# A change to a kernel

A Trainium2 kernel in raw Bass. Each change is traced through the code before it is run; then its result is given, and at the end why.

## The inputs

From the reference program:

~~~python
kernel_name = 'mk_seq_postln_d1_jaxref_r8_4fed11'
~~~

The reference program's inputs, by name, type and shape:

~~~text
L0_attn_x: float32 [4, 512, 256]
L0_attn_W_in: float32 [256, 512]
L0_attn_conv_w: float32 [256, 256, 4]
L0_attn_conv_b: float32 [256]
L0_attn_W_x: float32 [256, 160]
L0_attn_W_dt: float32 [128, 256]
L0_attn_b_dt: float32 [256]
L0_attn_A_log: float32 [256, 16]
L0_attn_D: float32 [256]
L0_attn_W_out: float32 [256, 256]
L0_ffn_w_router: float32 [256]
L0_ffn_wq: float32 [256, 2048]
L0_ffn_bq: float32 [2048]
L0_ffn_wk: float32 [256, 1024]
L0_ffn_bk: float32 [1024]
L0_ffn_wv: float32 [256, 1024]
L0_ffn_bv: float32 [1024]
L0_ffn_wo: float32 [2048, 256]
L0_ffn_w_gate: float32 [256, 1024]
L0_ffn_w_up: float32 [256, 1024]
L0_ffn_w_down: float32 [1024, 256]
L0_ffn_ln1_w: float32 [256]
L0_ffn_ln2_w: float32 [256]
~~~

## The kernel

This version passes the check below. Parts that the changes do not touch are left out, as marked.

~~~python
from contextlib import ExitStack
import numpy as np
import concourse.bass as bass
from concourse import mybir
F32 = mybir.dt.float32
BF16 = mybir.dt.bfloat16
ALU = mybir.AluOpType
ACT = mybir.ActivationFunctionType
AX = mybir.AxisListType
P = 128
HEAD_DIM = 128
N_HEADS = 16
N_KV = 8
CAPACITY = 0.125
ROPE_THETA = 10000.0
LN_EPS = 1e-5
# ... lines 17 to 29 stand in the diff
        self.uses = [0] * 8
    def add(self, name, bank):
        self.at[name] = (bank, self.uses[bank])
        self.uses[bank] += 1
# ... lines 34 to 37 left out
def block_kernel(nc, x, W_in, conv_w, conv_b, W_x, W_dt, b_dt, A_log, D, W_out, w_router, wq, bq, wk, bk, wv, bv,
                 wo, w_gate, w_up, w_down, ln1_w, ln2_w, inv_freq, out):
    B, L, DM = x.shape
    DIN, NST = A_log.shape
    TAPS = conv_w.shape[2]
    DTR = W_dt.shape[0]
    FF = w_gate.shape[1]
    C = L // P
    KD = DM // P
    K = max(1, int(L * CAPACITY))
    S = B * K
    ST = S // P
    PAD = TAPS - 1
    NCOL = DM + 1
# ... lines 52 to 54 left out
    fills = Fills()
    rest = [0]
    def add_rest(name):
        fills.add(name, 6 + rest[0] % 2)
# ... lines 59 to 75 stand in the diff
            if b >= 1:
# ... lines 77 to 86 left out
    for j in range(HQK // 2):
# ... lines 88 to 100 stand in the diff
    for f in range(FC):
# ... lines 102 to 106 left out
    with ExitStack() as ctx:
        def sb(name, shape, dt=F32):
            return ctx.enter_context(nc.sbuf_tensor(name, shape, dt))
        def sem(name):
            return ctx.enter_context(nc.semaphore(name))
# ... lines 112 to 114 left out
        def at(name):
            return bank[fills.at[name][0]]
        def wait_free(pe, name):
            i, k = fills.at[name]
            if k:
                pe.wait_ge(drained[i], k)
        def fill_done(name, ins):
            ins.then_inc(filled[fills.at[name][0]], 1)
        def wait_filled(eng, name):
            i, k = fills.at[name]
            eng.wait_ge(filled[i], k + 1)
        def drain_done(name, ins):
            ins.then_inc(drained[fills.at[name][0]], 1)
        def wait_drained(eng, name):
            i, k = fills.at[name]
            eng.wait_ge(drained[i], k + 1)
        ident = sb("ident", [P, P])
        ident16 = sb("ident16", [P, P], BF16)
        ones = sb("ones", [P, P])
        before = sb("before", [P, P])
# ... lines 135 to 141 left out
        def parts(name, shapes):
            whole = sb(name, [P, sum(int(np.prod(s)) for s in shapes)])
            cut, a = [], 0
            for s in shapes:
                n = int(np.prod(s))
                ap = whole[:, a:a + n]
                if len(s) == 2:
                    ap = ap.rearrange("p (a b) -> p a b", a=s[0])
                elif len(s) == 3:
                    ap = ap.rearrange("p (a b c) -> p a b c", a=s[0], b=s[1])
                cut.append(ap)
# ... lines 153 to 161 stand in the diff
        NVEC = 5 * KD + N_HEADS + 2 * N_KV
        vec_rows = sb("vec_rows", [NVEC, P])
        vec = sb("vec", [P, NVEC])
        CB, BDT, DSK, LN1, LN2 = (i * KD for i in range(5))
# ... lines 166 to 169 left out
        router = sb("router", [P, DM])
# ... lines 171 to 184 stand in the diff
        y_rows = y_buf[:].rearrange("p (s c d) -> p s c d", s=2, c=C)
# ... lines 186 to 188 left out
        stats = sb("stats", [P, C, 6])
# ... lines 190 to 196 stand in the diff
        place = sb("place", [P, C])
        onehot = sb("onehot", [P, B // 2, C, 2 * K])
        sel = sb("sel", [P, ST, NCOL])
        cosT = sb("cosT", [P, S])
        sinT = sb("sinT", [P, S])
        ss = sb("ss", [P, ST])
        rrms = sb("rrms", [P, ST])
        top = sb("top", [P, N_HEADS, 2])
# ... lines 205 to 212 stand in the diff
        w_o = front_b[:, 0:N_HEADS * DM].rearrange("p (h n) -> p h n", h=N_HEADS)
# ... lines 214 to 217 left out
        oT = copies[1][0][:, 0:N_HEADS * S].rearrange("p (h s) -> p h s", h=N_HEADS)
# ... lines 219 to 226 stand in the diff
        h_rows = earlier_words[:, 0:ST * DM].rearrange("p (t d) -> p t d", t=ST)
        hT = earlier_words[:, ST * DM:].rearrange("p (k s) -> p k s", k=KD)
        in_x = [sem(f"in_x{i}") for i in range(2)]
        in_w = {n: sem(f"in_{n}") for n in ("w_in", "conv", "vec", "w_x", "w_dt", "w_out", "a", "router", "freq",
                                            "w_qk", "w_v", "w_o", "w_gu", "w_dn")}
        consts = sem("consts")
        conv_pad = sem("conv_pad")
        a_ready = sem("a_ready")
        tables = sem("tables")
        angles = sem("angles")
# ... lines 237 to 242 stand in the diff
        sp_one = sem("sp_one")
        sp_log = sem("sp_log")
# ... lines 245 to 250 stand in the diff
        var_ready = sem("var_ready")
# ... lines 252 to 276 left out
        def _(sp):
# ... lines 278 to 281 left out
            def load(name, dst, src):
                sp.dma_start(dst, src).then_inc(in_w[name], 16)
# ... lines 284 to 293 left out
            load("freq", freq[:], inv_freq.rearrange("(o n) -> o n", o=1).partition_broadcast(P))
# ... lines 295 to 305 stand in the diff
            load("w_v", w_v, wv.rearrange("(k p) n -> p k n", p=P))
# ... lines 307 to 312 stand in the diff
            for b in range(B):
                sp.wait_ge(out_ready, C * (b + 1))
                sp.dma_start(out[b].rearrange("(c p) d -> p c d", p=P), out_rows[:, b % 2]).then_inc(stored[b % 2], 16)
            for i in range(2):
                sp.wait_ge(stored[i], 16 * (B // 2))
        @block.tensor
        def _(pe):
# ... lines 320 to 378 stand in the diff
                if piece in ("yt0", "yt1"):
                    wait_drained(pe, ("hT", (b + 1) * NST - 1, 0))
                    wait_drained(pe, ("hT", (b + 1) * NST - 1, 1))
# ... lines 382 to 399 left out
                elif piece == "pf":
                    pe.wait_ge(chosen_ready, b + 1)
                    mm = pe.matmul(t[:, 0:C], before[:], chosen[:], start=True, stop=True)
                    for w in range(1, C):
                        mm = pe.matmul(t[:, w:C], ones[:], chosen[:, 0:C - w], start=False, stop=True,
# ... lines 405 to 431 stand in the diff
                    for i in range(2):
# ... lines 433 to 439 left out
            pe.wait_ge(in_w["conv"], 16)
            taps = conv_raw[:].rearrange("p o (i t) -> p o i t", t=TAPS)
            for k in range(TAPS):
                wait_free(pe, ("cw", k))
                for i in range(KD):
                    for o in range(KD):
# ... lines 446 to 458 stand in the diff
                        for piece in TAIL_AT.get(n, ()):
# ... lines 460 to 509 left out
            def turn_probs(h):
                name = ("pT", h)
# ... lines 512 to 518 stand in the diff
                kv = h // (N_HEADS // N_KV)
                wait_free(pe, name)
                wait_drained(pe, ("pT", h))
                if h == 0:
                    for v in range(4):
                        wait_drained(pe, ("v", v))
                pe.matmul(at(name)[:, 0:S], v_rows[:, 0, kv * P:(kv + 1) * P], probsT[:, h % 2, 0:S], start=True, stop=True)
                mm = pe.matmul(at(name)[:, P:S], v_rows[:, 1, kv * P:(kv + 1) * P], probsT[:, h % 2, S:S + P],
                               start=False, stop=True, skip_group_check=True)
                fill_done(name, mm)
            def project(h):
                wait_drained(pe, ("o", h))
                for p in range(ST):
                    if h == 0:
                        wait_free(pe, ("wo", p))
                    mm = pe.matmul(at(("wo", p))[:, 0:DM], oT[:, h, p * P:(p + 1) * P], w_o[:, h, :],
                                   start=(h == 0), stop=(h == N_HEADS - 1))
# ... lines 536 to 550 stand in the diff
            for f in range(FC):
                wait_free(pe, ("gu", f))
                for i in range(2):
                    col = i * FF + f * P
# ... lines 555 to 581 left out
        def _(act):
            seq = [0]
            def link(ins):
                seq[0] += 1
                ins.then_inc(act_seq, 1)
                act.wait_ge(act_seq, seq[0])
            def copy_out(name, dst, src=None, func=ACT.Copy, **kw):
                wait_filled(act, name)
                drain_done(name, act.activation(dst, at(name)[:] if src is None else src, func, **kw))
            def flat(ap):
                return ap.rearrange("p a b -> p (a b)")
            def front(b, piece):
                o = int(piece[-1]) if piece[-1].isdigit() else 0
                name = (piece, b)
# ... lines 596 to 626 stand in the diff
                    copy_out(name, pre[:, o, :], func=ACT.Identity, bias=vec[:, BDT + o:BDT + o + 1])
                elif piece == "sp":
# ... lines 629 to 642 stand in the diff
                    o = int(piece[-1])
                    if b >= 1:
                        act.wait_ge(x1_ready, b)
                    copy_out(name, flat(z[:, 2 * o:2 * o + 2, :]))
# ... lines 647 to 656 stand in the diff
                    u = KD * t + h
                    if n == 0 and h == 0:
# ... lines 659 to 666 stand in the diff
            link(act.activation(a_exp[:], a_exp[:], ACT.Exp))
            act.activation(a_neg[:], a_exp[:], ACT.Copy, scale=-1.0).then_inc(a_ready, 1)
# ... lines 669 to 682 stand in the diff
                make_decay(t)
# ... lines 684 to 689 stand in the diff
                        for piece in TAIL_AT.get(n, ()):
# ... lines 691 to 704 left out
            for j in range(HQK // 2):
# ... lines 706 to 715 left out
                drain_done(name, last)
# ... lines 717 to 735 stand in the diff
            rows_to_T("h2T", LN2)
            for f in range(FC):
# ... lines 738 to 740 left out
                act.activation(gate_s[:, f % 2, :], at(("gu", f))[:, 0:S], ACT.Silu).then_inc(gate_act, 1)
        @block.vector
        def _(dve):
            seq = [0]
            def link(ins):
                seq[0] += 1
                ins.then_inc(dve_seq, 1)
# ... lines 748 to 760 stand in the diff
                    name = ("hT", t, c // 2)
# ... lines 762 to 765 left out
                    if n == 0:
                        if b >= 2:
                            wait_filled(dve, ("yt1", b - 2))
# ... lines 769 to 771 left out
                        last = dve.scalar_tensor_tensor(out=y, in0=src, scalar=weight, in1=y, op0=ALU.mult, op1=ALU.add)
# ... lines 773 to 779 stand in the diff
            def tail(b, piece):
                o = int(piece[-1]) if piece[-1].isdigit() else 0
                name = (piece, b)
                if piece in ("yt0", "yt1"):
# ... lines 784 to 786 left out
                    ins = dve.scalar_tensor_tensor(out=gT[:, o, :], in0=uT[b % 2][:, o, :],
# ... lines 788 to 803 left out
                elif piece == "sb":
                    wait_filled(dve, name)
                    dve.wait_ge(x1_ready, b + 1)
                    for c in range(C):
# ... lines 808 to 810 left out
                        ins = dve.scalar_tensor_tensor(out=junk[:, 1, :], in0=at(name)[:], scalar=score,
# ... lines 812 to 839 left out
# ... lines 840 to 848 stand in the diff
# ... lines 849 to 885 left out
            for j in range(HQK // 2):
# ... lines 887 to 889 left out
                for src, tab in ((qk_raw, cosT), (qk_swap, sinT)):
                    part = src[:, j % 2]
# ... lines 892 to 908 stand in the diff
                    drain_done(("pT", h), dve.tensor_copy(probsT[:, h % 2, :], at(("pT", h))[:, 0:3 * P]))
            for p in range(ST):
                wait_filled(dve, ("wo", p))
                drain_done(("wo", p), dve.tensor_tensor(x_att[:, p, :], at(("wo", p))[:, 0:DM], sel[:, p, 0:DM], ALU.add))
# ... lines 913 to 919 left out
            for f in range(FC):
                dve.wait_ge(gate_act, f + 1)
                wait_filled(dve, ("gu", f))
                ins = dve.tensor_tensor(mT[:, f, :], gate_s[:, f % 2, :], at(("gu", f))[:, S:], ALU.mult)
# ... lines 924 to 951 left out
        def _(pool):
            seq = [0]
            def link(ins):
                seq[0] += 1
                ins.then_inc(pool_seq, 1)
                pool.wait_ge(pool_seq, seq[0])
# ... lines 958 to 966 left out
            for c in range(C):
                ins = pool.affine_select(earlier[:, c, :], earlier[:, c, :], [[-1, L]], ALU.is_gt, 0.0, base=P * c,
                                         channel_multiplier=1)
            const(ins)
            const(pool.iota(slot_no[:], [[1, K]], base=0, channel_multiplier=0, allow_small_or_imprecise_dtypes=True))
# ... lines 972 to 1009 stand in the diff
            def tail(b, piece):
                if piece in ("yt0", "yt1"):
                    o = int(piece[-1])
                    wait_drained(pool, (piece, b))
                    pool.wait_ge(silu_ready, b + 1)
                    pool.tensor_tensor(gT[:, o, :], gT[:, o, :], silu_r[b % 2][:, o, :], ALU.mult).then_inc(g_ready, 1)
# ... lines 1016 to 1040 left out
            def rms(count):
                pool.wait_ge(sel_stat, count)
                inv_sqrt(rrms[:], ss[:], RMS_EPS, 1.0 / DM).then_inc(sel_rstd, 1)
            rms(1)
            for j in range(HQK // 2):
                pool.wait_ge(rope_parts, 2 * (j + 1))
# ... lines 1047 to 1055 stand in the diff
                pool.wait_ge(out_var, b + 1)
# ... lines 1057 to 1078 left out
~~~

## The check

Each version is built for the chip and then run in the instruction-level simulator with its race detector on. The run must end, and the outputs must be finite and agree with the reference within bounds. A version can fail by a data race, a semaphore race, a deadlock, NaN or inf, wrong values, a read of memory that it has not written, or a refusal by the build. The simulator fills memory that was never written with NaN and refuses most reads of bytes that still belong to an earlier tile.

## Change 1, to the kernel above

~~~diff
--- before.py
+++ after.py
@@ -17,13 +17,14 @@
 RMS_EPS = 1e-6
 ROUND = 1.5 * 2.0**23
 TWO_PI = 2.0 * np.pi
+LAG_TURN, LAG_MIX, LAG_OUT = 2, 3, 4
 NEG = -1.0e38
-FRONT_AT = {0: ("xT0",), 1: ("xT1",), 2: ("xc0",), 3: ("xc1",), 4: ("r0", "r1"), 5: ("cv0",), 6: ("cv1",),
-            7: ("silu",), 8: ("dt", "bc"), 9: ("dl0", "dl1"), 10: ("sp",), 13: ("du0",), 14: ("du1",)}
+FRONT_AT = {0: ("xT0", "xT1"), 1: ("cv0a", "cv0b"), 2: ("cv0c", "cv0d"), 3: ("cv1a", "cv1b"), 4: ("cv1c", "cv1d"),
+            5: ("su",), 6: ("dt", "bc"), 7: ("cr", "dl0", "dl1"), 8: ("sp",), 9: ("rs",), 10: ("r0",), 11: ("r1", "sr")}
 FRONT = [x for n in sorted(FRONT_AT) for x in FRONT_AT[n]]
-TAIL_AT = {1: ("yt0",), 2: ("yt1",), 3: ("o0",), 4: ("o1",), 5: ("ln",), 8: ("sb",), 10: ("pf",), 12: ("ga",)}
+TAIL_AT = {1: ("yt0", "yt1"), 4: ("o0",), 6: ("o1",), 7: ("ln",), 10: ("sb",), 12: ("pf",), 13: ("ga", "cs")}
 TAIL = [x for n in sorted(TAIL_AT) for x in TAIL_AT[n]]
-NO_FILL = ("silu", "sp", "ln")
+NO_FILL = ("su", "sr", "sp", "rs", "ln")
 class Fills:
     def __init__(self):
         self.at = {}
@@ -59,17 +60,27 @@
         rest[0] += 1
     def add_pieces(b, pieces):
         for piece in pieces:
-            if piece not in NO_FILL:
+            if piece == "cs" and b % 2 == 0:
+                continue
+            if piece[:2] == "cv":
+                if piece[-1] == "a":
+                    fills.add((piece[:3], b), 1)
+            elif piece not in NO_FILL:
                 add_rest((piece, b))
     add_rest("vec")
     for k in range(TAPS):
         add_rest(("cw", k))
+    add_rest("wT")
+    for i in range(4):
+        add_rest(("vc", i))
     add_pieces(0, FRONT)
+    for t in range(2):
+        fills.add(("bb", t), 0)
     for b in range(B):
         for n in range(NST):
             t = b * NST + n
-            for h in range(KD):
-                fills.add(("bu", t, h), h)
+            if t + 2 < B * NST:
+                fills.add(("bb", t + 2), 0)
             if t >= 1:
                 for cp in range(2):
                     fills.add(("hT", t - 1, cp), 2 + 2 * ((t - 1) % 2) + cp)
@@ -88,13 +99,13 @@
         fills.add(("qk", j), 3 + j % 3)
     for v in range(4):
         fills.add(("v", v), 6 + v % 2)
-    for i in range(N_HEADS + 3):
+    for i in range(N_HEADS + LAG_OUT):
         if i < N_HEADS:
-            fills.add(("sc", i), i % 2)
-        if 1 <= i <= N_HEADS:
-            fills.add(("pT", i - 1), 2 + (i - 1) % 2)
-        if 2 <= i <= N_HEADS + 1:
-            fills.add(("o", i - 2), 4 + (i - 2) % 2)
+            fills.add(("sc", i), i % 3)
+        if 0 <= i - LAG_TURN < N_HEADS:
+            fills.add(("pT", i - LAG_TURN), 3 + (i - LAG_TURN) % 2)
+        if 0 <= i - LAG_MIX < N_HEADS:
+            fills.add(("o", i - LAG_MIX), 5)
     for p in range(ST):
         fills.add(("wo", p), 6 + p)
     fills.add("h2T", 0)
@@ -153,9 +164,10 @@
                 a += n
             return whole, cut
         conv_raw = sb("conv_raw", [P, KD, DIN * TAPS])
-        front_a, (conv_t, w_in_s, xT) = parts("front_a", [(TAPS, KD, DIN), (KD, 2 * DIN), (KD, L)])
+        front_a, (conv_t, w_in_s, w_inT, _) = parts("front_a", [(TAPS, KD, DIN), (KD, 2 * DIN), (KD, DM), (KD, DM)])
+        conv_x = conv_raw[:].rearrange("p a b -> p (a b)").rearrange("p (t k o) -> p t k o", t=TAPS, k=KD)
         front_b, (rT, pre, sp_e, sp_l, xsT) = parts("front_b", [(KD, L)] * 5)
-        front_c, (xcT, sp_w) = parts("front_c", [(KD, PAD + L), (KD, L)])
+        front_c, (xT, sp_w) = parts("front_c", [(KD, PAD + L), (KD, L)])
         w_x_s = sb("w_x_s", [P, KD, DTR + 2 * NST])
         w_dt_s = sb("w_dt_s", [P, DIN])
         w_out_s = sb("w_out_s", [P, KD, DM])
@@ -171,14 +183,22 @@
         freq = sb("freq", [P, HEAD_DIM // 2])
         cos_tab = sb("cos_tab", [P, C, HEAD_DIM])
         sin_tab = sb("sin_tab", [P, C, HEAD_DIM])
-        copies = [parts(f"copy{i}", [(KD, L)] * 4 + [(C, DM)] * 2) for i in range(2)]
-        silu_r, uT, resT, delta, du_rows, x_rows = ([copies[i][1][j] for i in range(2)] for j in range(6))
+        copies = [parts(f"copy{i}", [(KD, L)] * 5 + [(C, DM)]) for i in range(2)]
+        silu_r, uT, resT, delta, duT, x_rows = ([copies[i][1][j] for i in range(2)] for j in range(6))
         dtT = sb("dtT", [P, L])
         bc_rows = sb("bc_rows", [P, 2, C, 2 * NST])
-        NDA = 8
-        scan_in = sb("scan_in", [P, NDA * L + 2 * C * DM])
+        NDA = 6
+        scan_in = sb("scan_in", [P, NDA * L + 2 * KD * L + 2 * L])
         decay = scan_in[:, 0:NDA * L].rearrange("p (s l) -> p s l", s=NDA)
-        bu_rows = scan_in[:, NDA * L:].rearrange("p (s c d) -> p s c d", s=2, c=C)
+        bu = scan_in[:, NDA * L:(NDA + 2 * KD) * L].rearrange("p (s k l) -> p s k l", s=2, k=KD)
+        PIECE = 32
+        NPIECE = 2 * PIECE + NST
+        pieces = sb("pieces", [NPIECE, 2, L], BF16)
+        spread = sb("spread", [NPIECE, NST, P], BF16)
+        bcT = sb("bcT", [2 * NST, L])
+        rest1 = sb("rest1", [NST, L])
+        mid16 = sb("mid16", [NST, L], BF16)
+        b_wide = scan_in[:, (NDA + 2 * KD) * L:].rearrange("p (s l) -> p s l", s=2)
         state_buf = sb("state", [P, 4 * L])
         state = state_buf[:].rearrange("p (s l) -> p s l", s=4)
         y_buf = sb("y", [P, 2 * C * DM])
@@ -190,7 +210,7 @@
         mv = sb("mv", [P, C, 2])
         rstd = sb("rstd", [P, C])
         x1 = sb("x1", [P, B * C, NCOL])
-        junk = sb("junk", [P, 2, L])
+        junk = sb("junk", [P, 2, L], BF16)
         score_diag = sb("score_diag", [P, C, P])
         ranks = sb("ranks", [P, 2, C])
         chosen = sb("chosen", [P, C])
@@ -205,8 +225,6 @@
         bias = sb("bias", [P, N_HEADS, 2])
         sums = sb("sums", [P, N_HEADS, 2])
         rsum = sb("rsum", [P, N_HEADS, 2])
-        x_att = sb("x_att", [P, ST, DM])
-        gate_s = sb("gate_s", [P, 2, S])
         gate = sb("gate", [P, ST, 2])
         w_dn = conv_raw[:].rearrange("p a b -> p (a b)").rearrange("p (f n) -> p f n", f=FC)
         w_gu = front_a[:].rearrange("p (k n) -> p k n", k=KD)
@@ -219,8 +237,10 @@
         v_rows = copies[1][0][:, N_HEADS * S:].rearrange("p (t n) -> p t n", t=ST)
         qk_raw = state_buf[:, 0:4 * S].rearrange("p (a b s) -> p a b s", a=2, b=2)
         qk_swap = state_buf[:, 4 * S:].rearrange("p (a b s) -> p a b s", a=2, b=2)
-        probs = y_buf[:, 0:6 * P].rearrange("p (a s) -> p a s", a=2)
-        probsT = y_buf[:, 6 * P:12 * P].rearrange("p (a s) -> p a s", a=2)
+        probs = y_buf[:, 0:9 * P].rearrange("p (a s) -> p a s", a=3)
+        probsT = y_buf[:, 9 * P:15 * P].rearrange("p (a s) -> p a s", a=2)
+        x_att = state_buf[:, 0:ST * DM].rearrange("p (t d) -> p t d", t=ST)
+        gate_s = state_buf[:, ST * DM:ST * DM + 2 * S].rearrange("p (a s) -> p a s", a=2)
         out_rows = y_rows
         selT = gT_buf[:].rearrange("p (t l) -> p t l", t=ST)
         change = score_diag[:].rearrange("p a b -> p (a b)").rearrange("p (t d) -> p t d", t=ST)
@@ -237,6 +257,7 @@
         dve_seq = sem("dve_seq")
         act_seq = sem("act_seq")
         pool_seq = sem("pool_seq")
+        u_ready = sem("u_ready")
         silu_ready = sem("silu_ready")
         res_ready = sem("res_ready")
         sp_exp = sem("sp_exp")
@@ -245,6 +266,12 @@
         sp_max = sem("sp_max")
         du_ready = sem("du_ready")
         bu_made = sem("bu_made")
+        scanned = sem("scanned")
+        pieces_clear = sem("pieces_clear")
+        top16 = sem("top16")
+        rest_made = sem("rest_made")
+        mid_made = sem("mid_made")
+        low16 = sem("low16")
         decay_made = sem("decay_made")
         skip_added = sem("skip_added")
         g_ready = sem("g_ready")
@@ -295,11 +322,11 @@
             load("w_out", w_out_s[:], W_out.rearrange("(k p) n -> p k n", p=P))
             load_x(1)
             load("router", router[:], w_router.rearrange("(o n) -> o n", o=1).partition_broadcast(P))
-            sp.wait_ge(tables, 4)
-            load("w_dn", w_dn, w_down.rearrange("(f p) n -> p f n", p=P))
             for b in range(2, B):
                 load_x(b)
-            wait_filled(sp, ("du1", B - 1))
+            wait_filled(sp, ("r1", B - 1))
+            wait_filled(sp, ("dl1", B - 1))
+            sp.wait_ge(silu_ready, B)
             sp.wait_ge(sp_max, B)
             sp.wait_ge(du_ready, B)
             sp.wait_ge(res_ready, B)
@@ -307,6 +334,7 @@
             load("w_o", w_o, wo.rearrange("(h p) n -> p h n", p=P))
             load("w_gu", w_gu[:, :, 0:FF], w_gate.rearrange("(k p) n -> p k n", p=P))
             load("w_gu", w_gu[:, :, FF:], w_up.rearrange("(k p) n -> p k n", p=P))
+            load("w_dn", w_dn, w_down.rearrange("(f p) n -> p f n", p=P))
             wait_drained(sp, ("o1", B - 2))
             load("w_qk", w_qk[:, :, 0:N_HEADS * HEAD_DIM], wq.rearrange("(k p) n -> p k n", p=P))
             load("w_qk", w_qk[:, :, N_HEADS * HEAD_DIM:], wk.rearrange("(k p) n -> p k n", p=P))
@@ -320,59 +348,61 @@
             def turn(dst, src):
                 return pe.transpose(dst, src, ident[:])
             pe.wait_ge(consts, N_CONST)
+            def convolve(b, o, quarter):
+                name = (f"cv{o}", b)
+                if quarter == 0:
+                    wait_free(pe, name)
+                    wait_drained(pe, ("xT0", b))
+                    wait_drained(pe, ("xT1", b))
+                    pe.wait_ge(conv_pad, 1)
+                for j in range(2 * quarter, 2 * quarter + 2):
+                    k, i = j // KD, j % KD
+                    if b == 0:
+                        wait_drained(pe, ("vc", 2 * i + k // 2))
+                    mm = pe.matmul(at(name)[:], conv_x[:, k, i, o * P:(o + 1) * P], xT[:, i, k:k + L],
+                                   start=(j == 0), stop=(j == TAPS * KD - 1))
+                if quarter == 3:
+                    fill_done(name, mm)
             def front(b, piece):
                 o = int(piece[-1]) if piece[-1].isdigit() else 0
                 name = (piece, b)
                 if piece in NO_FILL:
                     return
+                if piece[:2] == "cv":
+                    return convolve(b, int(piece[2]), "abcd".index(piece[3]))
                 wait_free(pe, name)
                 t = at(name)
                 if piece in ("xT0", "xT1"):
                     pe.wait_ge(in_x[b % 2], 16 * (b // 2 + 1))
                     for c in range(C):
                         mm = turn(t[:, c * P:(c + 1) * P], x_rows[b % 2][:, c, o * P:(o + 1) * P])
-                elif piece in ("xc0", "xc1", "r0", "r1"):
-                    pe.wait_ge(in_w["w_in"], 16)
-                    wait_drained(pe, ("xT0", b))
-                    wait_drained(pe, ("xT1", b))
-                    col = (0 if piece[0] == "x" else DIN) + o * P
+                elif piece in ("r0", "r1"):
                     for k in range(KD):
-                        mm = pe.matmul(t[:], w_in_s[:, k, col:col + P], xT[:, k, :], start=(k == 0), stop=(k == KD - 1))
-                elif piece in ("cv0", "cv1"):
-                    wait_drained(pe, ("xc0", b))
-                    wait_drained(pe, ("xc1", b))
-                    pe.wait_ge(conv_pad, 1)
-                    for j in range(TAPS * KD):
-                        k, i = j // KD, j % KD
-                        if b == 0:
-                            wait_drained(pe, ("cw", k))
-                        mm = pe.matmul(t[:], conv_t[:, k, i, o * P:(o + 1) * P], xcT[:, i, k:k + L],
-                                       start=(j == 0), stop=(j == TAPS * KD - 1))
+                        mm = pe.matmul(t[:], w_in_s[:, k, DIN + o * P:DIN + (o + 1) * P], xT[:, k, PAD:],
+                                       start=(k == 0), stop=(k == KD - 1))
                 elif piece == "dt":
                     pe.wait_ge(in_w["w_x"], 16)
-                    pe.wait_ge(silu_ready, b + 1)
+                    pe.wait_ge(u_ready, b + 1)
                     for k in range(KD):
                         mm = pe.matmul(t[:], w_x_s[:, k, 0:DTR], uT[b % 2][:, k, :], start=(k == 0), stop=(k == KD - 1))
                 elif piece == "bc":
+                    for k in range(KD):
+                        mm = pe.matmul(t[0:2 * NST, :], w_x_s[:, k, DTR:DTR + 2 * NST], uT[b % 2][:, k, :],
+                                       start=(k == 0), stop=(k == KD - 1))
+                elif piece == "cr":
+                    wait_drained(pe, ("bc", b))
                     for c in range(C):
-                        for k in range(KD):
-                            mm = pe.matmul(t[:, c * 2 * NST:(c + 1) * 2 * NST], uT[b % 2][:, k, c * P:(c + 1) * P],
-                                           w_x_s[:, k, DTR:DTR + 2 * NST], start=(k == 0), stop=(k == KD - 1))
+                        mm = pe.transpose(t[:, c * 2 * NST:(c + 1) * 2 * NST], bcT[:, c * P:(c + 1) * P],
+                                          ident[0:2 * NST, 0:2 * NST])
                 elif piece in ("dl0", "dl1"):
                     pe.wait_ge(in_w["w_dt"], 16)
                     wait_drained(pe, ("dt", b))
                     mm = pe.matmul(t[:], w_dt_s[:, o * P:(o + 1) * P], dtT[:], start=True, stop=True)
-                elif piece in ("du0", "du1"):
-                    pe.wait_ge(du_ready, b + 1)
-                    for c in range(2):
-                        for k in range(KD):
-                            a = c * DM + k * P
-                            mm = turn(t[:, a:a + P], sp_w[:, k, (2 * o + c) * P:(2 * o + c + 1) * P])
                 fill_done(name, mm)
             def tail(b, piece):
                 o = int(piece[-1]) if piece[-1].isdigit() else 0
                 name = (piece, b)
-                if piece in NO_FILL:
+                if piece in NO_FILL or (piece == "cs" and b % 2 == 0):
                     return
                 wait_free(pe, name)
                 t = at(name)
@@ -405,27 +435,27 @@
                                        skip_group_check=True)
                 elif piece == "ga":
                     pe.wait_ge(onehot_ready, C * (b + 1))
-                    pe.wait_ge(tables, 4)
                     r = K * (b % 2)
                     for c in range(C):
-                        pick = onehot[:, b // 2, c, r:r + K]
-                        mm = pe.matmul(t[r:r + K, 0:NCOL], pick, x1[:, C * b + c, :], start=(c == 0), stop=(c == C - 1))
+                        mm = pe.matmul(t[r:r + K, 0:NCOL], onehot[:, b // 2, c, r:r + K], x1[:, C * b + c, :],
+                                       start=(c == 0), stop=(c == C - 1))
+                elif piece == "cs":
+                    pe.wait_ge(tables, 4)
                     for i, tab in enumerate((cos_tab, sin_tab)):
-                        a = NCOL + 1 + i * K
                         for c in range(C):
-                            mm = pe.matmul(t[:, a:a + K], tab[:, c, :], onehot[:, b // 2, c, r:r + K],
-                                           start=(c == 0), stop=(c == C - 1), skip_group_check=True)
+                            mm = pe.matmul(t[:, i * P:(i + 1) * P], tab[:, c, :], onehot[:, b // 2, c, :],
+                                           start=(c == 0), stop=(c == C - 1))
                 fill_done(name, mm)
-            def turn_bu(t, h):
-                name = ("bu", t, h)
+            def widen(t):
+                b, n = t // NST, t % NST
+                name = ("bb", t)
                 wait_free(pe, name)
-                pe.wait_ge(bu_made, C * (t + 1))
-                for c in range(C):
-                    mm = turn(at(name)[:, c * P:(c + 1) * P], bu_rows[:, t % 2, c, h * P:(h + 1) * P])
-                fill_done(name, mm)
+                if n == 0:
+                    pe.wait_ge(mid_made, 2 * (b + 1))
+                    pe.wait_ge(low16, b + 1)
+                fill_done(name, pe.matmul(at(name)[:], spread[:, n, :], pieces[:, b % 2, :], start=True, stop=True))
             def turn_state(t):
-                for h in range(KD):
-                    wait_drained(pe, ("bu", t, h))
+                pe.wait_ge(scanned, KD * (t + 1))
                 for cp in range(2):
                     name = ("hT", t, cp)
                     wait_free(pe, name)
@@ -446,13 +476,33 @@
                         a = i * DIN + o * P
                         mm = turn(at(("cw", k))[:, a:a + P], taps[:, o, i * P:(i + 1) * P, k])
                 fill_done(("cw", k), mm)
+            wait_free(pe, "wT")
+            pe.wait_ge(in_w["w_in"], 16)
+            for i in range(KD):
+                for j in range(KD):
+                    a = i * DM + j * P
+                    mm = turn(at("wT")[:, a:a + P], w_in_s[:, j, i * P:(i + 1) * P])
+            fill_done("wT", mm)
+            wait_drained(pe, "wT")
+            for v in range(4):
+                j, k = v // 2, 2 * (v % 2)
+                wait_free(pe, ("vc", v))
+                wait_drained(pe, ("cw", k))
+                wait_drained(pe, ("cw", k + 1))
+                for i in range(KD):
+                    mm = pe.matmul(at(("vc", v))[:].rearrange("p (t o) -> p t o", t=2), w_inT[:, i, j * P:(j + 1) * P],
+                                   conv_t[:, k:k + 2, i, :], start=(i == 0), stop=(i == KD - 1))
+                fill_done(("vc", v), mm)
             for piece in FRONT:
                 front(0, piece)
+            pe.wait_ge(pieces_clear, 2)
+            widen(0)
+            widen(1)
             for b in range(B):
                 for n in range(NST):
                     t = b * NST + n
-                    for h in range(KD):
-                        turn_bu(t, h)
+                    if t + 2 < B * NST:
+                        widen(t + 2)
                     if t >= 1:
                         turn_state(t - 1)
                     if b >= 1:
@@ -512,7 +562,7 @@
                 wait_free(pe, name)
                 pe.wait_ge(normed, 2 * (h + 1))
                 for i, a in enumerate((0, P, S)):
-                    mm = turn(at(name)[:, i * P:(i + 1) * P], probs[:, h % 2, a:a + P])
+                    mm = turn(at(name)[:, i * P:(i + 1) * P], probs[:, h % 3, a:a + P])
                 fill_done(name, mm)
             def mix(h):
                 name = ("o", h)
@@ -536,15 +586,15 @@
                     if h == N_HEADS - 1:
                         fill_done(("wo", p), mm)
             pe.wait_ge(in_w["w_o"], 16)
-            for i in range(N_HEADS + 3):
+            for i in range(N_HEADS + LAG_OUT):
                 if i < N_HEADS:
                     scores(i)
-                if 1 <= i <= N_HEADS:
-                    turn_probs(i - 1)
-                if 2 <= i <= N_HEADS + 1:
-                    mix(i - 2)
-                if i >= 3:
-                    project(i - 3)
+                if 0 <= i - LAG_TURN < N_HEADS:
+                    turn_probs(i - LAG_TURN)
+                if 0 <= i - LAG_MIX < N_HEADS:
+                    mix(i - LAG_MIX)
+                if i >= LAG_OUT:
+                    project(i - LAG_OUT)
             rows_to_T("h2T", 2 * ST)
             pe.wait_ge(in_w["w_gu"], 32)
             wait_drained(pe, "h2T")
@@ -596,31 +646,44 @@
                 if piece in ("xT0", "xT1"):
                     if b >= 1:
                         act.wait_ge(res_ready, b)
-                    copy_out(name, xT[:, o, :])
-                elif piece in ("xc0", "xc1"):
-                    copy_out(name, xcT[:, o, PAD:])
+                    copy_out(name, xT[:, o, PAD:])
                 elif piece in ("r0", "r1"):
+                    if b >= 1:
+                        act.wait_ge(silu_ready, b)
                     copy_out(name, rT[:, o, :])
-                elif piece in ("cv0", "cv1"):
+                elif piece in ("cv0d", "cv1d"):
+                    o = int(piece[2])
                     if b == 0 and o == 0:
                         wait_drained(act, "vec")
                     if b >= 1:
                         act.wait_ge(res_ready, b)
-                    copy_out(name, xsT[:, o, :], func=ACT.Identity, bias=vec[:, CB + o:CB + o + 1])
-                elif piece == "silu":
+                    copy_out((piece[:3], b), xsT[:, o, :], func=ACT.Identity, bias=vec[:, CB + o:CB + o + 1])
+                elif piece == "su":
                     wait_drained(act, ("cv1", b))
-                    wait_drained(act, ("cv0", b))
+                    act.activation(uT[b % 2], xsT, ACT.Silu).then_inc(u_ready, 1)
+                elif piece == "sr":
                     wait_drained(act, ("r1", b))
                     wait_drained(act, ("r0", b))
                     if b >= 2:
                         act.wait_ge(g_ready, KD * (b - 1))
-                    act.activation(silu_r[b % 2], rT, ACT.Silu)
-                    act.activation(uT[b % 2], xsT, ACT.Silu).then_inc(silu_ready, 1)
+                    act.activation(silu_r[b % 2], rT, ACT.Silu).then_inc(silu_ready, 1)
+                    if b == 0:
+                        rope_tables()
                     act.preload_act_table_set("natural_log_exp_and_others")
                 elif piece == "dt":
+                    act.preload_act_table_set("natural_log_exp_and_others")
                     copy_out(name, dtT[:])
                 elif piece == "bc":
+                    copy_out(name, bcT[:], at(name)[0:2 * NST, :])
+                    wait_drained(act, name)
+                    if b == 0:
+                        act.wait_ge(pieces_clear, 1)
+                    act.activation(pieces[0:NST, b % 2, :], bcT[0:NST, :], ACT.Copy).then_inc(top16, 1)
+                elif piece == "cr":
                     copy_out(name, flat(bc_rows[:, b % 2]), at(name)[:, 0:C * 2 * NST])
+                    act.wait_ge(rest_made, b + 1)
+                    act.activation(mid16[:], rest1[:], ACT.Copy).then_inc(mid_made, 1)
+                    act.activation(pieces[PIECE:PIECE + NST, b % 2, :], rest1[:], ACT.Copy).then_inc(mid_made, 1)
                 elif piece in ("dl0", "dl1"):
                     if b >= 1:
                         act.wait_ge(sp_max, b)
@@ -629,14 +692,19 @@
                     wait_drained(act, ("dl0", b))
                     wait_drained(act, ("dl1", b))
                     if b >= 1:
-                        wait_filled(act, ("du1", b - 1))
+                        act.wait_ge(du_ready, b)
                     link(act.activation(sp_l, pre, ACT.Abs))
                     act.activation(sp_e, sp_l, ACT.Exp, scale=-1.0).then_inc(sp_exp, 1)
                     act.wait_ge(sp_one, b + 1)
                     act.wait_ge(sp_exp, b + 1)
                     act.activation(sp_l, sp_w, ACT.Ln).then_inc(sp_log, 1)
-                elif piece in ("du0", "du1"):
-                    copy_out(name, flat(du_rows[b % 2][:, 2 * o:2 * o + 2, :]))
+            def rope_tables():
+                half = HEAD_DIM // 2
+                act.wait_ge(angles, 1)
+                ang = z[:, 0:2, :].rearrange("p a b -> p (a b)").rearrange("p (c f) -> p c f", c=C)
+                for tab, f0, sign in ((cos_tab, 0, 1.0), (sin_tab, half, -1.0)):
+                    act.activation(tab[:, :, 0:half], ang[:, :, f0:f0 + half], ACT.Sin, scale=sign).then_inc(tables, 1)
+                    act.activation(tab[:, :, half:], ang[:, :, f0:f0 + half], ACT.Sin).then_inc(tables, 1)
             def tail(b, piece):
                 name = (piece, b)
                 if piece in ("o0", "o1"):
@@ -647,10 +715,15 @@
                 elif piece == "ga":
                     r = K * (b % 2)
                     wait_filled(act, name)
-                    act.activation(sel[r:r + K, b // 2, :], at(name)[r:r + K, 0:NCOL], ACT.Copy)
-                    act.activation(cosT[:, b * K:(b + 1) * K], at(name)[:, NCOL + 1:NCOL + 1 + K], ACT.Copy)
-                    drain_done(name, act.activation(sinT[:, b * K:(b + 1) * K],
-                                                    at(name)[:, NCOL + 1 + K:NCOL + 1 + 2 * K], ACT.Copy))
+                    drain_done(name, act.activation(sel[r:r + K, b // 2, :], at(name)[r:r + K, 0:NCOL], ACT.Copy))
+                elif piece == "cs" and b % 2 == 1:
+                    wait_filled(act, name)
+                    act.activation(cosT[:, (b // 2) * P:(b // 2 + 1) * P], at(name)[:, 0:P], ACT.Copy)
+                    drain_done(name, act.activation(sinT[:, (b // 2) * P:(b // 2 + 1) * P], at(name)[:, P:2 * P], ACT.Copy))
+            def copy_wide(t):
+                if t >= 2:
+                    act.wait_ge(bu_made, t - 1)
+                copy_out(("bb", t), b_wide[:, t % 2, :])
             def make_decay(t):
                 b, n = t // NST, t % NST
                 for h in range(KD):
@@ -659,8 +732,7 @@
                         act.wait_ge(sp_max, b + 1)
                         act.wait_ge(du_ready, b + 1)
                     if u >= NDA:
-                        v = u - NDA
-                        wait_drained(act, ("bu", v // KD, v % KD))
+                        act.wait_ge(scanned, u - NDA + 1)
                     act.activation(decay[:, u % NDA, :], delta[b % 2][:, h, :], ACT.Exp,
                                    scale=a_neg[:, h, n:n + 1]).then_inc(decay_made, 1)
             act.wait_ge(in_w["a"], 16)
@@ -669,14 +741,14 @@
             copy_out("vec", vec[:], at("vec")[:, 0:NVEC])
             for k in range(TAPS):
                 copy_out(("cw", k), flat(conv_t[:, k]))
-            half = HEAD_DIM // 2
-            act.wait_ge(angles, 1)
-            ang = conv_raw[:, 0, 0:C * 2 * half].rearrange("p (c f) -> p c f", c=C)
-            for tab, f0, sign in ((cos_tab, 0, 1.0), (sin_tab, half, -1.0)):
-                act.activation(tab[:, :, 0:half], ang[:, :, f0:f0 + half], ACT.Sin, scale=sign).then_inc(tables, 1)
-                act.activation(tab[:, :, half:], ang[:, :, f0:f0 + half], ACT.Sin).then_inc(tables, 1)
+            copy_out("wT", flat(w_inT))
+            for v in range(4):
+                j, k = v // 2, 2 * (v % 2)
+                copy_out(("vc", v), conv_x[:, k:k + 2, j, :], at(("vc", v))[:].rearrange("p (t o) -> p t o", t=2))
             for piece in FRONT:
                 front(0, piece)
+            copy_wide(0)
+            copy_wide(1)
             act.wait_ge(a_ready, 1)
             LEAD = NDA // KD - 1
             for t in range(LEAD):
@@ -684,6 +756,8 @@
             for b in range(B):
                 for n in range(NST):
                     t = b * NST + n
+                    if t + 2 < B * NST:
+                        copy_wide(t + 2)
                     if t + LEAD < B * NST:
                         make_decay(t + LEAD)
                     if b >= 1:
@@ -717,19 +791,19 @@
             for v in range(4):
                 copy_out(("v", v), v_rows[:, v // 2, (v % 2) * 512:(v % 2 + 1) * 512])
             scale = float(HEAD_DIM) ** -0.5
-            for i in range(N_HEADS + 2):
+            for i in range(N_HEADS + LAG_MIX):
                 if i < N_HEADS:
                     h = i
                     act.wait_ge(top_ready, h + 1)
                     wait_filled(act, ("sc", h))
-                    if h >= 2:
-                        wait_filled(act, ("pT", h - 2))
-                    act.activation(probs[:, h % 2, 0:P], at(("sc", h))[:, 0:P], ACT.Exp, bias=bias[:, h, 0:1],
+                    if h >= 3:
+                        wait_filled(act, ("pT", h - 3))
+                    act.activation(probs[:, h % 3, 0:P], at(("sc", h))[:, 0:P], ACT.Exp, bias=bias[:, h, 0:1],
                                    scale=scale, accum_out=sums[:, h, 0:1])
-                    drain_done(("sc", h), act.activation(probs[:, h % 2, P:], at(("sc", h))[:, P:P + S], ACT.Exp,
+                    drain_done(("sc", h), act.activation(probs[:, h % 3, P:], at(("sc", h))[:, P:P + S], ACT.Exp,
                                                          bias=bias[:, h, 1:2], scale=scale, accum_out=sums[:, h, 1:2]))
-                if i >= 2:
-                    h = i - 2
+                if i >= LAG_MIX:
+                    h = i - LAG_MIX
                     w = BV + h // (N_HEADS // N_KV)
                     copy_out(("o", h), oT[:, h, :], at(("o", h))[:, 0:S], func=ACT.Identity, bias=vec[:, w:w + 1])
             act.activation(gate[:, :, 0:1], sel[:, :, DM:DM + 1], ACT.Exp, scale=-1.0).then_inc(gate_exp, 1)
@@ -748,13 +822,12 @@
                 dve.wait_ge(dve_seq, seq[0])
             def scan(t):
                 for h in range(KD):
-                    name = ("bu", t, h)
-                    wait_filled(dve, name)
+                    dve.wait_ge(bu_made, t + 1)
                     dve.wait_ge(decay_made, KD * t + h + 1)
                     if t >= 2:
                         wait_filled(dve, ("hT", t - 2, 1))
-                    drain_done(name, dve.tensor_tensor_scan(
-                        state[:, 2 * (t % 2) + h, :], decay[:, (KD * t + h) % NDA, :], at(name)[:], 0.0, ALU.mult, ALU.add))
+                    dve.tensor_tensor_scan(state[:, 2 * (t % 2) + h, :], decay[:, (KD * t + h) % NDA, :],
+                                           bu[:, t % 2, h, :], 0.0, ALU.mult, ALU.add).then_inc(scanned, 1)
             def weigh(t):
                 b, n = t // NST, t % NST
                 for c in range(C):
@@ -773,7 +846,27 @@
                     if c % 2:
                         drain_done(name, last)
             def front(b, piece):
-                if piece == "sp":
+                if piece == "bc":
+                    dve.wait_ge(top16, b + 1)
+                    if b >= 1:
+                        dve.wait_ge(mid_made, 2 * b)
+                    dve.tensor_tensor(rest1[:], bcT[0:NST, :], pieces[0:NST, b % 2, :], ALU.subtract).then_inc(rest_made, 1)
+                elif piece == "cr":
+                    dve.wait_ge(mid_made, 2 * b + 1)
+                    dve.wait_ge(rest_made, b + 1)
+                    dve.tensor_tensor(pieces[2 * PIECE:, b % 2, :], rest1[:], mid16[:], ALU.subtract).then_inc(low16, 1)
+                elif piece == "sp" and b == 0:
+                    dve.wait_ge(sp_exp, 1)
+                    dve.tensor_scalar(sp_w, sp_e, 1.0, None, ALU.add).then_inc(sp_one, 1)
+                    dve.wait_ge(sp_one, 1)
+                    link(dve.scalar_tensor_tensor(out=sp_e, in0=sp_w, scalar=-1.0, in1=sp_e, op0=ALU.add, op1=ALU.subtract))
+                    link(dve.scalar_tensor_tensor(out=sp_e, in0=pre, scalar=0.0, in1=sp_e, op0=ALU.max, op1=ALU.subtract))
+                    dve.wait_ge(sp_log, 1)
+                    dve.tensor_tensor(delta[0], sp_l, sp_e, ALU.add).then_inc(sp_max, 1)
+                    dve.wait_ge(sp_max, 1)
+                    dve.wait_ge(u_ready, 1)
+                    dve.tensor_tensor(duT[0], delta[0], uT[0], ALU.mult).then_inc(du_ready, 1)
+                elif piece == "sp":
                     dve.wait_ge(sp_log, b + 1)
                     dve.scalar_tensor_tensor(out=sp_l, in0=pre, scalar=0.0, in1=sp_l, op0=ALU.max,
                                              op1=ALU.add).then_inc(sp_max, 1)
@@ -840,9 +933,8 @@
             half = HEAD_DIM // 2
             dve.wait_ge(consts, N_CONST)
             dve.wait_ge(in_w["freq"], 16)
-            wait_filled(dve, ("cw", TAPS - 1))
-            ang = conv_raw[:, 0, 0:C * 2 * half].rearrange("p (c f) -> p c f", c=C)
-            turns = conv_raw[:, 1, 0:C * 2 * half].rearrange("p (c f) -> p c f", c=C)
+            ang, turns = (z[:, 2 * i:2 * i + 2, :].rearrange("p a b -> p (a b)").rearrange("p (c f) -> p c f", c=C)
+                          for i in range(2))
             for c in range(C):
                 for f0 in (0, half):
                     ins = dve.tensor_scalar(ang[:, c, f0:f0 + half], freq[:], token_no[:, c:c + 1], None, ALU.mult)
@@ -892,17 +984,19 @@
                     dve.tensor_tensor(part, part, tab[:].unsqueeze(1).to_broadcast([P, 2, S]), ALU.mult)\
                        .then_inc(rope_parts, 1)
             scale = float(HEAD_DIM) ** -0.5
-            for i in range(N_HEADS + 1):
+            for i in range(N_HEADS + LAG_TURN):
                 if i < N_HEADS:
                     h = i
                     wait_filled(dve, ("sc", h))
                     dve.tensor_reduce(top[:, h, 0:1], at(("sc", h))[:, 0:P], AX.X, ALU.max)
                     link(dve.tensor_reduce(top[:, h, 1:2], at(("sc", h))[:, P:P + S], AX.X, ALU.max))
                     dve.tensor_scalar(bias[:, h, :], top[:, h, :], -scale, None, ALU.mult).then_inc(top_ready, 1)
-                if i >= 1:
+                if 1 <= i <= N_HEADS:
                     h = i - 1
                     wait_drained(dve, ("sc", h))
                     dve.reciprocal(rsum[:, h, :], sums[:, h, :]).then_inc(rsum_ready, 1)
+                if i >= LAG_TURN:
+                    h = i - LAG_TURN
                     wait_filled(dve, ("pT", h))
                     if h >= 2:
                         wait_filled(dve, ("o", h - 2))
@@ -972,38 +1066,39 @@
             const(pool.iota(token_no[:], [[P, C]], base=0, channel_multiplier=1, allow_small_or_imprecise_dtypes=True))
             const(pool.memset(half_pow[:], -0.5))
             const(pool.memset(sums[:], 0.0))
-            pool.memset(xcT[:, :, 0:PAD], 0.0).then_inc(conv_pad, 1)
+            pool.memset(xT[:, :, 0:PAD], 0.0).then_inc(conv_pad, 1)
+            pool.memset(pieces[:], 0.0).then_inc(pieces_clear, 1)
+            link(pool.memset(spread[:], 0.0))
+            for j in range(3):
+                link(pool.affine_select(spread[:], spread[:], [[-1, NST], [0, P]], ALU.not_equal, 1.0,
+                                        base=-PIECE * j, channel_multiplier=1))
+            pool.sem_inc(pieces_clear, 1)
             def front(b, piece):
-                if piece == "silu":
+                if piece == "rs":
                     for name in ("xT0", "xT1", "cv0", "cv1"):
                         wait_drained(pool, (name, b))
                     if b >= 2:
                         wait_filled(pool, ("o1", b - 2))
-                    pool.tensor_tensor(resT[b % 2], xT, xsT, ALU.add).then_inc(res_ready, 1)
-                elif piece == "sp":
+                    pool.tensor_tensor(resT[b % 2], xT[:, :, PAD:], xsT, ALU.add).then_inc(res_ready, 1)
+                elif piece == "sp" and b > 0:
                     pool.wait_ge(sp_exp, b + 1)
-                    if b >= 1:
-                        wait_filled(pool, ("du1", b - 1))
                     pool.tensor_scalar(sp_w, sp_e, 1.0, 1.0, ALU.add, ALU.mult).then_inc(sp_one, 1)
                     pool.wait_ge(sp_log, b + 1)
                     link(pool.tensor_scalar(sp_w, sp_w, -1.0, 1.0, ALU.add, ALU.mult))
                     link(pool.tensor_tensor(sp_e, sp_e, sp_w, ALU.subtract))
                     pool.wait_ge(sp_max, b + 1)
                     link(pool.tensor_tensor(delta[b % 2], sp_l, sp_e, ALU.add))
-                    pool.wait_ge(silu_ready, b + 1)
-                    pool.tensor_tensor(sp_w, delta[b % 2], uT[b % 2], ALU.mult).then_inc(du_ready, 1)
+                    pool.wait_ge(u_ready, b + 1)
+                    pool.tensor_tensor(duT[b % 2], delta[b % 2], uT[b % 2], ALU.mult).then_inc(du_ready, 1)
             def make_bu(t):
-                b, n = t // NST, t % NST
-                if n == 0:
-                    wait_drained(pool, ("bc", b))
-                    wait_drained(pool, ("du0", b))
-                    wait_drained(pool, ("du1", b))
+                b = t // NST
+                wait_drained(pool, ("bb", t))
+                if t % NST == 0:
+                    pool.wait_ge(du_ready, b + 1)
                 if t >= 2:
-                    for h in range(KD):
-                        wait_filled(pool, ("bu", t - 2, h))
-                for c in range(C):
-                    pool.tensor_scalar(bu_rows[:, t % 2, c, :], du_rows[b % 2][:, c, :], bc_rows[:, b % 2, c, n:n + 1],
-                                       1.0, ALU.mult, ALU.mult).then_inc(bu_made, 1)
+                    pool.wait_ge(scanned, KD * (t - 1))
+                pool.tensor_tensor(bu[:, t % 2], duT[b % 2], b_wide[:, t % 2, :].unsqueeze(1).to_broadcast([P, KD, L]),
+                                   ALU.mult).then_inc(bu_made, 1)
             def inv_sqrt(dst, var, eps, scale=1.0):
                 link(pool.tensor_scalar(dst, var, scale, eps, ALU.mult, ALU.add))
                 return pool.tensor_tensor(dst, dst, half_pow[:, 0:dst.shape[1]], ALU.pow)
@@ -1047,9 +1142,9 @@
                 pool.tensor_tensor(qkT[:, 2 * j:2 * j + 2, :], qk_raw[:, j % 2], qk_swap[:, j % 2], ALU.add).then_inc(roped, 1)
             for h in range(N_HEADS):
                 pool.wait_ge(rsum_ready, h + 1)
-                pool.tensor_scalar(probs[:, h % 2, 0:P], probs[:, h % 2, 0:P], rsum[:, h, 0:1], 1.0, ALU.mult,
+                pool.tensor_scalar(probs[:, h % 3, 0:P], probs[:, h % 3, 0:P], rsum[:, h, 0:1], 1.0, ALU.mult,
                                    ALU.mult).then_inc(normed, 1)
-                pool.tensor_scalar(probs[:, h % 2, P:], probs[:, h % 2, P:], rsum[:, h, 1:2], 1.0, ALU.mult,
+                pool.tensor_scalar(probs[:, h % 3, P:], probs[:, h % 3, P:], rsum[:, h, 1:2], 1.0, ALU.mult,
                                    ALU.mult).then_inc(normed, 1)
             rms(2)
             for b in range(B):
~~~

### Trace

1. Hunks in order.
 - Constants: new `LAG_*`, `FRONT_AT`, `TAIL_AT`, `NO_FILL`.
 - Fills: `cv*` move to bank 1, `bb` takes bank 0 in place of `bu`, and `wT` and `vc` are added. `sc` takes banks 0-2, `pT` 3-4, `o` 5.
 - Buffers: `xT` and `front_a`/`front_c` are recut, `conv_x` aliases `conv_raw`, `duT` replaces `du_rows`, `scan_in` is recut. `pieces`, `spread`, `bcT`, `rest1`, `mid16` are new. `junk` is BF16. `probs` gets three slots. `x_att` and `gate_s` move into `state_buf`.
 - Semaphores: `u_ready`, `scanned`, `pieces_clear`, `top16`, `rest_made`, `mid_made`, `low16`.
 - Engines: SP moves `w_dn`; PE, ACT, DVE and Pool get fused convolution, B-widening by matmul, SBUF scan input, a DVE softplus for b=0, rope angles in `z`, and deeper attention lags.

2. Shapes. The code implies C=4, L=512, DM=DIN=256, KD=2, TAPS=4, NST=16, K=64, S=256, B=4. `scan_in` was 8·512+2·4·256=6144 words and is now 6·512+2·1024+2·512=6144. `copies` stay 6144 words and `front_a` keeps its size (1024 words swapped). New tensors cost 2+4+2+2+1=11 KiB per partition; `junk`, `x_att`, `gate_s` give back 2+2+2. The net is about 5 KiB; the total cannot be formed because allocations are left out.

3. Is the fused convolution right? `wT` gives `w_inT[c, i, dm]`, and `vc` v=(j, k//2) contracts `w_inT[:, i, j*P:...]` with `conv_t[:, k:k+2, i, :]`, N=2·256=512, one bank. `conv_x[:, k, j, :]` is therefore W_in times tap k, and `xT[:, i, k:k+L]` with zeroed PAD columns is the matching input. `convolve` waits on `("vc", 2*i + k//2)`, the number under which that block was copied. The product is the old one by linearity.

4. `conv_x` overwrites `conv_raw`, the source of the tap transposes. ACT's `copy_out(("vc", v))` follows a PE fill issued after all `cw` transposes, and the Trainium skill's TensorE page states that matmuls complete in program order. The angles no longer sit there; they are in `z`, and the `w_dn` load now follows `wait_filled(sp, ("r1", B - 1))`, behind the last convolution on PE.

5. Bank order. PE setup order is vec, cw, wT, vc, FRONT(0), bb0, bb1; the adds have the same order. `cv0` is filled at quarter 3 and drained at ACT's `cv0d`; `cv1a` then meets `wait_free`. `cs` is skipped for even b in the adds and on PE, and ACT drains it only for odd b. Counts agree.

6. The three-piece split. `bcT` rows 0-15 are B. ACT writes the bf16 top; DVE `rest1 = bcT - top`; ACT rounds it into `mid16` and `pieces[32:48]`; DVE writes `pieces[64:80] = rest1 - mid16`. Starts 0, 32, 64 are quadrant aligned. `spread` gets 1.0 where p-32j-n=0, j=0..2, so one bf16 matmul of 80 rows sums the three in fp32 PSUM. PE waits `pieces_clear` 2, `mid_made` 2(b+1), `low16` b+1. Unused rows were zeroed.

7. Could reuse of these buffers race? `rest1` at b waits `mid_made` 2b, so both ACT reads of b-1 are done; DVE's own read raises `low16`, for which PE waits before the `bb` fills of b-1, and DVE's `bu_made` wait in `scan` comes behind those fills and before the rewrite. `mid16` at b follows `rest_made` b+1, which DVE raises after its `low16` subtraction of b-1. `pieces[b%2]` is rewritten at batch b+2, after ACT has copied every `bb` of batch b, so the PE reads are finished. Each slot closes.

8. `pieces_clear` has two increments, from the memset and from `pool.sem_inc`. Can ACT's wait for 1 be met by the wrong one? The `sem_inc` stands behind four `link` waits on later Pool instructions; the engine queue is FIFO, so the memset's increment comes first.

9. Scan ring. t=0: `make_bu(0)` waits `("bb",0)` drained and `du_ready` 1. t=2: `scanned` 2, scan(0) done with `bu` slot 0. t=20: `scanned` 38, scans through 18. `copy_wide(t)` waits `bu_made` t-1, so `make_bu(t-2)` has read that slot. Decay u=6 waits `scanned` 1; u=127 waits 122, the scan of u=121. `turn_state` waits `scanned` 2(t+1), and state slots wait on `("hT", t-2, 1)`.

10. Deadlock in the ring? At t, ACT copies bb(t+2) after make_bu(t), which needs bb(t) from two trips earlier and scan(t-2). The decay lead is 6//2-1=2, and decay t+2 needs scan(t-1). Each wait points backwards. The Pool and DVE loop bodies are left out; the printed waits contain no cycle.

11. The `uT` write lost its `g_ready` wait: `su` writes `uT[b%2]` with no wait for DVE's skip product of b-2. Front(b) runs in trip b-1, `su` at n=5. ACT's `o0` of batch b-2 is at n=4, and its `wait_filled` depends on PE contracting `gT`, made after that DVE read. The PE `g_ready` wait itself lies in left-out lines; `silu_r` keeps its own.

12. `xT` is still read by `r0`/`r1` at n=10-11; ACT drained those fills before the next `xT0`, and `res_ready` covers Pool. `rT` waits `silu_ready` b.

13. Softplus at b=0: DVE forms w=e+1, (w-1)-e, max(pre,0) minus that, then adds ln w. This is the old sum. `sp_one` and `du_ready` get their first increment from DVE and later ones from Pool. Pool's second waits `sp_exp` 2, which ACT raises after `du_ready` 1, so the increments are ordered.

14. Rope: `z[:, 0:2, :]` is 512 words = 4·128. ACT reads it in `sr` of front(0), before its own `z` writes in tail(0). DVE's angles must precede its scan loop; their printed place near the loop preamble fits, though the neighbours are left out.

15. Attention. `probs` 1152 + `probsT` 768 = 1920 of 2048 words. Exp h waits `pT(h-3)`. At i=5 PE does scores 5, turn 3, mix 2, project 1. Mix 2 needs o(1) drained, ACT trip 4, which needs top 4 and pT 1. The last trip i=19 projects head 15; ACT ends at i=18, DVE at 17 with reciprocals to head 15. No cycle appears.

16. `x_att` covers `state_buf` words 0-511 and `gate_s` 512-1023, over `qk_raw`. DVE writes `x_att` after `wo` fills, which follow scores that need Pool's `roped` adds. SP's loads into old front buffers wait `silu_ready`, `sp_max`, `du_ready`, `res_ready` at B. `bc_rows` reuse is also behind `o0`.

17. Weighing. No certain fault appears. Residual risks are SBUF space (about 5 KiB net), uses of `junk` as BF16 in left-out lines, and unseen loop bodies. The riskiest access, `su` into `uT`, is closed by ACT's `o0` wait. The forecast is a pass.

Verdict before the run: it passes the check (chance of passing: 75 in 100).

### Result

The version passed the check.

## Why change 1 passed

A near version deadlocked:

~~~text
DeadlockException: Deadlock detected!
simulate(): machine quiescent with 8 timeline(s) still parked — deadlock:
  Core 0: ACT waits for PL, PL waits for PE, PE waits for ACT.
  Core 0: ACT is stuck at I-2298 (EventSemaphore, just before kernel.py:640): bu_made (Sem148) is 22 and must be >= 23. PL I-5027 (TensorTensor, kernel.py:1100) would add 1, but comes 2 instructions after I-5024, where PL is stuck; 41 more instructions would add to it.
  Core 0: PL is stuck at I-5024 (TensorTensor, kernel.py:1082): filled6 (Sem106) is 18 and must be >= 20. PE I-677 (Matmult, kernel.py:400) would add 1, but comes 16 instructions after I-656, where PE is stuck; 23 more instructions would add to it.
[cut]
~~~

From that version to this one:

~~~diff
--- before.py
+++ after.py
@@ -21,9 +21,9 @@
 NEG = -1.0e38
 FRONT_AT = {0: ("xT0", "xT1"), 1: ("cv0a", "cv0b"), 2: ("cv0c", "cv0d"), 3: ("cv1a", "cv1b"), 4: ("cv1c", "cv1d"),
-            5: ("su",), 6: ("dt", "bc"), 7: ("cr", "dl0", "dl1"), 8: ("sp",), 10: ("r0",), 11: ("r1", "sr")}
+            5: ("su",), 6: ("dt", "bc"), 7: ("cr", "dl0", "dl1"), 8: ("sp",), 9: ("rs",), 10: ("r0",), 11: ("r1", "sr")}
 FRONT = [x for n in sorted(FRONT_AT) for x in FRONT_AT[n]]
-TAIL_AT = {1: ("yt0", "yt1"), 5: ("o0",), 8: ("o1",), 9: ("ln",), 12: ("sb",), 14: ("pf",), 15: ("ga", "cs")}
+TAIL_AT = {1: ("yt0", "yt1"), 4: ("o0",), 6: ("o1",), 7: ("ln",), 10: ("sb",), 12: ("pf",), 13: ("ga", "cs")}
 TAIL = [x for n in sorted(TAIL_AT) for x in TAIL_AT[n]]
-NO_FILL = ("su", "sr", "sp", "ln")
+NO_FILL = ("su", "sr", "sp", "rs", "ln")
 class Fills:
     def __init__(self):
@@ -1075,5 +1075,5 @@
             pool.sem_inc(pieces_clear, 1)
             def front(b, piece):
-                if piece == "su":
+                if piece == "rs":
                     for name in ("xT0", "xT1", "cv0", "cv1"):
                         wait_drained(pool, (name, b))
~~~

Pool's residual add into `resT[b % 2]` could most easily have broken it. For b >= 2 it first runs `wait_filled(pool, ("o1", b - 2))`, and Pool also makes the scan inputs in the same stream. In trip b-1 the pieces of `front(b)` and `tail(b - 2)` run together, so that `o1` belongs to the same trip. Here `o1` stands at n=6 and `rs` at n=9, so PE can reach the fill while Pool is still making inputs.

In the near version the add hung on `su` at n=5, with `o1` at n=8. The message fits trip b=1: `bu_made` 22 means t=0 to 21, through n=5. ACT needs 23, the value that `copy_wide(24)` waits for (t - 1), issued at t=22, n=6. Pool stands at kernel.py:1082, which by the last hunk's line numbers is the residual add; its only wait on a fill is the `o1` wait, here filled6 >= 20 with 18. Its next `make_bu` comes 2 instructions later. PE is 16 instructions short of the next increment of filled6, a `dl0` or `dl1` matmul (kernel.py:400) that comes before the `o1` fill, and is likely waiting for ACT to drain a `bb`. The cycle is Pool, PE, ACT.

The rule comes from the code and the message: engines take their streams in order, so a Pool wait must not need a PE fill that itself needs later Pool work. Moving only `rs`, or only `o1`, is not run.

On a chip. No chip run of this version is shown, and a pass in the simulator leaves that open.

The trace in hindsight. The forecast was right. Step 10 comes nearest to deciding it: it follows ACT's `bu_made` wait and finds the scan ring pointing backwards. It never places Pool's `wait_filled(pool, ("o1", b - 2))` at n=9 against `o1` at n=6, the pair on which this turns, so its deadlock check is incomplete. Step 11 uses the same comparison of slots for `su` and `o0`, correctly. Steps 2, 10, 11, 14 and 16 lean partly on left-out lines. The simulator pass settles the doubts about SBUF space, `junk` as BF16 and the unseen loop bodies for this run.

To carry over. When pieces of work move between slots of an in-order software pipeline, compare for each cross-engine wait the slot of the waiter with the slot of the awaited fill in the same trip, and check that no engine in between needs later work from the waiter.
